# A change to a kernel

A Trainium2 kernel in raw Bass. Each change is traced through the code before it is run; then its result is given, and at the end why.

## The inputs

The reference program's inputs, by name, type and shape:

~~~text
L0_attn_x: float32 [1, 2048, 128]
L0_attn_ln_g: float32 [128]
L0_attn_ln_b: float32 [128]
L0_attn_w1_w: float32 [128, 128]
L0_attn_w1_b: float32 [128]
L0_attn_v1_w: float32 [128, 128]
L0_attn_v1_b: float32 [128]
L0_attn_w2_w: float32 [128, 128]
L0_attn_w2_b: float32 [128]
L0_attn_conv_w: float32 [128, 1, 3]
L0_attn_A_log: float32 [128, 16]
L0_attn_D_skip: float32 [128]
L0_attn_W_dt: float32 [128, 128]
L0_attn_b_dt: float32 [128]
L0_attn_W_B: float32 [128, 16]
L0_attn_W_C: float32 [128, 16]
L0_ffn_Wr: float32 [128, 8]
L0_ffn_br: float32 [8]
L0_ffn_W1: float32 [8, 128, 512]
L0_ffn_b1: float32 [8, 512]
L0_ffn_W2: float32 [8, 512, 128]
L0_ffn_b2: float32 [8, 128]
L0_c: float32 [1, 128]
L0_wmod: float32 [128, 768]
L1_attn_Wq: float32 [128, 128]
L1_attn_bq: float32 [128]
L1_attn_Wk: float32 [128, 128]
L1_attn_bk: float32 [128]
L1_attn_Wv: float32 [128, 128]
L1_attn_bv: float32 [128]
L1_attn_Wo: float32 [128, 128]
L1_attn_bo: float32 [128]
L1_ffn_router_w: float32 [8, 128]
L1_ffn_w1: float32 [8, 128, 512]
L1_ffn_w2: float32 [8, 512, 128]
L1_c: float32 [1, 128]
L1_wmod: float32 [128, 768]
~~~

## The kernel

This version passes the check below. Parts that the changes do not touch are left out, as marked.

~~~python
from contextlib import ExitStack
import numpy as np
import concourse.bass as bass
from concourse import mybir
F32 = mybir.dt.float32
BF16 = mybir.dt.bfloat16
ALU = mybir.AluOpType
ACT = mybir.ActivationFunctionType
AX = mybir.AxisListType
D = 128
L = 2048
C = 512
NC = L // C
TILES = L // 128
TPC = C // 128
# ... lines 16 to 26 left out
COLS = ["ln_g", "ln_b", "w1_b", "v1_b", "w2_b", "b_dt", "D_skip", "conv0", "conv1", "conv2",
        "c0", "c1", "bq", "bk", "bo", "part1", "part2"]
# ... lines 29 to 31 left out
MATS = ["mean", "ident", "w1", "v1", "w2", "W_dt", "W_BC", "WqT", "WkT", "WvT", "WoT", "group", "rotate", "bv_rows", "b2_rows"]
FIRST_MATS = 4
MAT = {n: i for i, n in enumerate(MATS)}
SA, CA, GA, SB, CB, GB = range(6)
NE = 8
# ... lines 37 to 41 left out
BLOCKS = 2 * L // 128 + NE - 1
# ... lines 43 to 48 left out
PLACE = ["earlier", "lane", "step", "block", "pair", "no_reset", "token", "spare", "expert", "first", "b1"]
PLACE_SIZE = {"earlier": 128, "lane": 128, "step": TILES, "block": BLOCKS, "pair": PAIRS, "no_reset": TILES * NE, "token": 1,
              "spare": BLOCKS, "expert": NE, "first": NE, "b1": HC * NE}
# ... lines 52 to 73 left out
def maxima_order():
    order = []
    for hf in range(2):
        for j in range(TPC):
            for c in range(NC):
                order += [(8 * hf + TPC * side + j, c, side) for side in range(2)]
    return order
PLAIN, APART, JOINED = range(3)
def joined_order():
    order = []
    for hf in range(2):
        for j in range(TPC):
            upper, lower = (8 * hf + TPC * side + j for side in range(2))
# ... lines 87 to 93 left out
READS = sum(kind != APART for *_, kind in MAXIMA)
def order_of(hs):
    return MAXIMA if hs else FIRST_MAXIMA
def reads(hs, p):
    before = SN + (SN + READS * (hs - 1) if hs else 0)
    return before + sum(kind != APART for *_, kind in order_of(hs)[:p])
# ... lines 100 to 105 left out
ROWS = 2 * SHIFT * TPC
# ... lines 107 to 111 left out
def build(nc, xT_in, cols_in, mats_in, wmod_in, bcsel_in, router_in, digits_in, cos_in, sin_in, spread_in, place_in, moe_in, out):
    with ExitStack() as ctx:
        def sb(name, shape, dt=F32):
            return ctx.enter_context(nc.sbuf_tensor(name, shape, dt))
# ... lines 116 to 120 left out
        psum = ctx.enter_context(nc.psum_tensor("psum", [128, 8, C], F32))
# ... lines 122 to 126 left out
        bcsel_f = sb("bcsel_f", [128, 2 * NS])
        bcsel = sb("bcsel", [128, 2 * NS], BF16)
        silu_c = sb("silu_c", [128, 2])
        mod = sb("mod", [128, 12])
        gate_sign = sb("gate_sign", [128, 4])
        gate_size = sb("gate_size", [128, 4])
# ... lines 133 to 138 stand in the diff
        ln_xc = sb("ln_xc", [128, L])
        ln_sq = sb("ln_sq", [128, 2, C])
        ln_std = sb("ln_std", [128, 2, TPC])
        ln_rstd = sb("ln_rstd", [128, 2, TPC])
        ln_xn = sb("ln_xn", [128, 2, C])
        def col(name):
            return cols[:, COL[name]:COL[name] + 1]
        def mat(name):
            return mats[:, MAT[name], :]
        def modc(layer, j):
            return mod[:, 6 * layer + j:6 * layer + j + 1]
# ... lines 150 to 161 left out
        thr_f = {n: sb(f"thr_{n}", [128, 1]) for n in ["count", "keep", "quota"]}
# ... lines 163 to 171 left out
        no_shift = sb("no_shift", [128, 2, TPC])
        max_parts = sb("max_parts", [128, 2, 2, SHIFT, TPC], BF16)
# ... lines 174 to 206 left out
        qkT = [attn_sb(n, [128, L]) for n in ("qT", "kT")]
        cosT = attn_sb("cosT", [128, L])
# ... lines 209 to 213 left out
        rope_cos = attn_sb("rope_cos", [128, 2, C])
# ... lines 215 to 219 left out
        apart_parts = rope_cos[:].rearrange("p a t -> p (a t)").bitcast(BF16)[:, 0:3 * C].rearrange("p (a t) -> p a t", a=3)
# ... lines 221 to 266 left out
        y_sum = sparse_sb("y_sum", [128, TILES, 128])
# ... lines 268 to 285 left out
        chunk_in = [sem(f"chunk_in{c}") for c in range(NC)]
# ... lines 287 to 293 left out
        constants_ready = sem("constants_ready")
        ln_in_ready = sem("ln_in_ready")
# ... lines 296 to 339 left out
        qk_ps, qk_raw, rot_ps = sem("qk_ps"), sem("qk_raw"), sem("rot_ps")
        tables_in = sem("tables_in")
        cos_ready, sin_ready, roped = sem("cos_ready"), sem("sin_ready"), sem("roped")
# ... lines 343 to 362 left out
        turned_ps, cols_ready, hidden_ps, hidden_ready, rows_ps, o_rows_ready = (
            sem(n) for n in ("turned_ps", "cols_ready", "hidden_ps", "hidden_ready", "rows_ps", "o_rows_ready"))
        put = [sem(f"put{k}") for k in range(OT_RING)]
        y_first, y_summed = sem("y_first"), sem("y_summed")
        logits_ready, exp_ready, route_step, shifted_ready = (sem(n) for n in ("logits_ready", "exp_ready", "route_step", "shifted_ready"))
        wide_ready, rep_ps, rep_ready, gates_final, gates_back, gates_ready, bias_ready = (
            sem(n) for n in ("wide_ready", "rep_ps", "rep_ready", "gates_final", "gates_back", "gates_ready", "bias_ready"))
# ... lines 370 to 376 stand in the diff
        def chunk(t, c):
            return t[:, c * C:(c + 1) * C]
        def half(t, hf):
            return t[:, hf * HALF:(hf + 1) * HALF]
        def side_rows(side):
            return slice(EXT * side, EXT * (side + 1))
# ... lines 383 to 404 left out
        def _(sp):
# ... lines 406 to 408 left out
            for c in range(NC):
                sp.dma_start(chunk(xT, c), chunk(xT_in, c)).then_inc(chunk_in[c], 16)
# ... lines 411 to 430 left out
            def attention():
                sp.wait_ge(ln_in_ready, 3 * NC)
                sp.dma_start(cosT[:], cos_in).then_inc(tables_in, 16)
                sp.dma_start(sinT[:], sin_in).then_inc(tables_in, 16)
                sp.dma_start(spread_sums[:], spread_in).then_inc(tables_in, 16)
# ... lines 436 to 453 left out
                def load_rows(h, u, hf, done):
# ... lines 455 to 457 left out
                    for side in range(2):
                        rows = rows_dram[hf, side * SHIFT * TPC:(side + 1) * SHIFT * TPC].rearrange("(s j) t -> s (j t)", j=TPC)
# ... lines 460 to 492 left out
            def sparse(layer):
                w1_in, w2_in = moe_in[layer]
                for c in range(NC):
                    sp.wait_ge(tok_copied, NC * layer + c + 1)
                    sp.dma_start(xtok_dram[c * C:(c + 1) * C].rearrange("(t p) d -> p t d", p=128),
                                 x_tok[:, c * TPC:(c + 1) * TPC, :]).then_inc(tok_stored, 16)
# ... lines 499 to 509 left out
                for c in range(NC):
                    for n in range(2):
                        rows = y_dram[n * L + c * C:n * L + (c + 1) * C].rearrange("(t p) d -> p t d", p=128)
                        sp.dma_start(y_in[:, n, c * TPC:(c + 1) * TPC, :], rows).then_inc(chunk_in[c], 16)
# ... lines 514 to 517 left out
            for c in range(NC):
                sp.wait_ge(ln_in_ready, 4 * NC + c + 1)
                sp.dma_start(chunk(out, c), chunk(xT, c)).then_inc(out_done, 16)
            sp.wait_ge(out_done, 16 * NC)
        @block.tensor
        def _(pe):
            mm = nc.tensor.matmul
            def modulation():
                pe.wait_ge(wmod_loaded, 16)
                pe.wait_ge(silu_c_ready, 1)
                for j in range(12):
                    i = mm(psum[:, 7, j:j + 1], wmod[:, j, :], silu_c[:, j // 6:j // 6 + 1],
                           start=True, stop=True)
                i.then_inc(mod_ps_ready, 1)
            def busy(space, count):
# ... lines 533 to 539 stand in the diff
                        pe.wait_ge(chunk_in[c], 16)
                    else:
                        pe.wait_ge(ln_in_ready, n - NC + 1)
                    if k > first:
                        pe.wait_ge(ln_xc_ready, n - NC + 1)
                    mm(psum[:, c, :], mat("mean"), chunk(sources[k - first], c), start=True, stop=True).then_inc(ln_mean_ready, 1)
                    if n == 1:
# ... lines 547 to 553 stand in the diff
                        pe.wait_ge(ln_xn_ready, n - NC + 1)
                    for t in range(TPC):
                        i = mm(psum[:, 4 + c, t:t + 1], ln_sq[:, c % 2, t * 128:(t + 1) * 128], mat("mean")[:, 0:1],
                               start=True, stop=True)
                    i.then_inc(ln_var_ready, 1)
                def spread_rstd(n):
                    c = n % NC
                    pe.wait_ge(ln_rstd_ready, n + 1)
                    for t in range(TPC):
                        i = mm(psum[:, 4 + c, t * 128:(t + 1) * 128],
                               ln_rstd[:, c % 2, t:t + 1].to_broadcast([128, 128]), mat("ident"), start=True, stop=True)
# ... lines 565 to 571 stand in the diff
                    logits(NC * first + NC - 1)
            def ssm_inputs():
                for c in range(NC):
                    pe.wait_ge(normed_ready, c + 1)
                    mm(psum[:, c, :], mat("w1"), chunk(normT, c), start=True, stop=True).then_inc(x1_v_ps, 1)
                    mm(psum[:, 4 + c, :], mat("v1"), chunk(normT, c), start=True, stop=True).then_inc(x1_v_ps, 1)
                pe.wait_ge(mats_loaded, 16)
                for c in range(NC):
                    pe.wait_ge(x1_ready, c + 1)
                    pe.wait_ge(v_ready, c + 1)
                    pe.wait_ge(u_ready, c + 1)
                    mm(psum[:, c, :], mat("W_dt"), chunk(uT, c), start=True, stop=True).then_inc(dt_bc_ps, 1)
                    mm(psum[:, 4 + c, :], mat("W_BC"), chunk(uT, c), start=True, stop=True).then_inc(dt_bc_ps, 1)
            def ssm_scan():
                def skip(hf):
                    if hf:
                        pe.wait_ge(yv_ready, hf)
                    for j in range(2):
                        mm(psum[:, Y_BANK + j, :], diag_skip[:], chunk(uT, 2 * hf + j),
                           start=True, stop=False, skip_group_check=True)
                def spread_c(n):
# ... lines 593 to 597 left out
                    for j in range(2):
                        at = hf * HALF + j * C
                        i = mm(psum[:, C_BANK + j, :], bcsel[:, NS + k:NS + k + 1].to_broadcast([128, 128]),
                               bc_parts[:, at:at + C], start=True, stop=True)
                    i.then_inc(c_bc_ready, 1)
                def add_y(n):
# ... lines 604 to 607 left out
                    for j in range(2):
                        i = mm(psum[:, Y_BANK + j, :], mat("ident"), ssm_g[:, n % 2, j * C:(j + 1) * C],
                               start=False, stop=n % NS == NS - 1, skip_group_check=True)
                    i.then_inc(y_added, 1)
                pe.wait_ge(bc_r1_ready, 2)
                pe.wait_ge(constants_ready, 6)
# ... lines 614 to 621 left out
            def ssm_out():
                for c in range(NC):
# ... lines 624 to 626 left out
                    mm(psum[:, c, :], mat("w2"), chunk(yvT, c), start=True, stop=True).then_inc(proj_ps, 1)
                busy(psum[:, 7, :], 10)
            def route(layer, c):
                done = (1 + 2 * layer) * NC
                if c == 0:
                    pe.wait_ge(router_loaded, 48)
                    pe.wait_ge(constants_ready, 4)
                pe.wait_ge(normed_ready, done + c + 1)
                for t in range(TPC * c, TPC * (c + 1)):
                    i = mm(psum[:, 4, t * NE:(t + 1) * NE], normT[:, t * 128:(t + 1) * 128], router_w[layer],
                           start=True, stop=True)
                if c == NC - 1:
                    i.then_inc(logits_ready, 1)
            def attention_inputs():
                done = 2 * NC
                pe.wait_ge(ln_xn_ready, 4 * NC)
                def project(m):
                    c, j = m // 2, m % 2
# ... lines 645 to 650 stand in the diff
                    pe.wait_ge(qk_raw, m + 1)
                    if m >= 2:
                        pe.wait_ge(sin_ready, m - 1)
                    mm(psum[:, 6 + j, :], mat("rotate"), chunk(qkT[j], c), start=True, stop=True).then_inc(rot_ps, 1)
                project(0)
                for m in range(2 * NC):
# ... lines 657 to 659 left out
                for t in range(TILES):
                    mm(psum[:, t // TPC, (t % TPC) * 128:(t % TPC + 1) * 128], normT[:, t * 128:(t + 1) * 128], mat("WvT"),
                       start=True, stop=True).then_inc(av_ps, 1)
            def attention():
                pe.wait_ge(constants_ready, 4)
                pe.wait_ge(roped, 2 * NC)
# ... lines 666 to 671 left out
                def ring(hs, u, p):
# ... lines 673 to 675 left out
                    elif hs:
                        free(hs - 1, max(q for q in range(SN) if ((u - 1) % UN + q) % RING == bank))
                    return psum[:, 4 + bank, :]
                def maxima(hs, u, p, turn=0):
                    qt, c, side, kind = order_of(hs)[p]
# ... lines 681 to 683 left out
                    if hs == 0 and p < DIRECT:
                        mm(bank, qkT[0][0:HD, qt * 128:(qt + 1) * 128], qkT[1][0:HD, c * C:(c + 1) * C],
                           start=True, stop=True).then_inc(s1_ps, 1)
                        return
                    at = qt // 8 * C + qt % TPC * 128
                    keys = L if kind == APART else c * C
                    mm(bank, q_stack[side_rows(side), u, 0, at:at + 128], k_stack[side_rows(side), u, keys:keys + C],
                       start=True, stop=True).then_inc(s1_ps, 1)
                def row(hs, hf, g, slot):
                    pe.wait_ge(max_parts_ready, hs * 2 + (hf + 3))
                    pe.wait_ge(p_ready, g + 1)
                    mm(psum[0:ROWS, 2 * slot, 0:128], max_parts[:, hf].rearrange("p d s j -> p (d s j)"), ident_b[:],
                       start=True, stop=True).then_inc(s2_ps, 1)
                def scores(u, kt, hf, slot, part, side):
                    k = (k_stack[:, u, :], k_ext[u // 2][:, u % 2, :])[part]
                    at = hf * C
                    return mm(psum[:, 2 * slot + side, :], k[side_rows(side), kt * 128:(kt + 1) * 128],
                              q_stack[side_rows(side), u, part, at:at + C], start=part == 0, stop=part == 1)
                def values(h, u, kt, rows):
# ... lines 703 to 706 left out
                    for j in range(NC):
                        i = mm(psum[32 * j:32 * j + VM, 7, :], v_head[:, u, kt, :], probs[:, kt % 4, j * C:(j + 1) * C],
                               start=kt == 0, stop=kt == KT - 1)
                    i.then_inc(pv_done, 1)
                def head(h, u, turn, following=NH):
# ... lines 712 to 716 left out
                    for kt in range(KT):
# ... lines 718 to 731 left out
                        elif h:
# ... lines 733 to 748 left out
            def attention_out():
# ... lines 750 to 752 left out
                for i in range(HD):
                    j = mm(banks(0, 4)[:, i * SPAN:(i + 1) * SPAN], spread_sums[:, i, :], sums[:], start=True, stop=True)
# ... lines 755 to 757 left out
                for c in range(NC):
                    pe.wait_ge(attn_ready, c + 1)
                    mm(psum[:, 4 + c, :], mat("WoT"), chunk(attnT, c), start=True, stop=True).then_inc(proj_ps, 1)
                busy(psum[:, 0, :], 10)
            def place(layer):
                for t in range(TILES):
                    i = mm(psum[:, t // TPC, t % TPC * 128:(t % TPC + 1) * 128], normT[:, t * 128:(t + 1) * 128], mat("ident"),
                           start=True, stop=True)
                    if t % TPC == TPC - 1:
# ... lines 767 to 769 left out
                mm(psum[:, 5, 0:TILES * NE], ones_b[:], hot, start=True, stop=True).then_inc(count_ps, 1)
                mm(psum[:, 6, 0:TILES * NE], tri_b[:], hot, start=True, stop=True).then_inc(count_ps, 1)
                busy(psum[:, 7, :], 16)
                pe.wait_ge(place_ready, PLACED[layer]["hot"])
                for q in range(PAIRS):
                    i = mm(psum[:, 7, 0:2 * BLOCKS], lane_hot[:, :, q], block_val[:, :, :, q].rearrange("p n b -> p (n b)"),
                           start=q == 0, stop=q == PAIRS - 1)
                i.then_inc(count_ps, 1)
            def spread_gates():
                pe.wait_ge(wide_ready, 1)
                pe.wait_ge(tok_copied, NC)
                for t in range(TILES):
# ... lines 782 to 787 stand in the diff
                    n = past + i
                    k = n % XG_RING
                    pe.wait_ge(got[k], 16 * (n // XG_RING + 1))
                    if n >= 2:
                        pe.wait_ge(cols_ready, n - 1)
                    mm(psum[:, 4 + n % 2, 0:128], x_got[:, k, :], mat("ident"), start=True, stop=True).then_inc(turned_ps, 1)
                def up(i):
# ... lines 795 to 800 left out
                    for hc in range(HC):
                        j = mm(psum[:, n % 3, hc * 128:(hc + 1) * 128], w1r[:, k, hc * 128:(hc + 1) * 128],
                               x_cols[:, n % COL_RING, :], start=True, stop=True)
                    j.then_inc(hidden_ps, 1)
                def down(i):
# ... lines 806 to 810 left out
                    for hc in range(HC):
                        j = mm(psum[:, 6 + n % 2, 0:128], hid[:, n % 2, hc, :], w2r[:, k, hc, :], start=hc == 0, stop=hc == HC - 1)
                    j.then_inc(rows_ps, 1)
                def count_round(rnd):
                    pe.wait_ge(thr_step, rnd * 5 + 4)
                    mm(psum[:, 3, 0:1], mat("group"), thr_f["keep"][:], start=True, stop=True).then_inc(thr_counted, 1)
                def gates_turned():
                    pe.wait_ge(gates_final, 1)
                    for t in range(TILES):
                        j = mm(psum[:, 3, t * NE:(t + 1) * NE], gate_valid[:, t * 128:(t + 1) * 128], placing("first"),
# ... lines 821 to 836 left out
                    if layer == 0 and i % 2 and i // 2 < ROUNDS:
                        count_round(i // 2)
                    if layer == 0 and i == GATES_TURNED:
                        gates_turned()
                if layer == 0:
                    pe.wait_ge(gates_ready, 2)
# ... lines 843 to 852 stand in the diff
            ssm_scan()
            ssm_out()
            layer_norms(2, xT, routed=0)
# ... lines 856 to 862 stand in the diff
            layer_norms(4, xT, routed=1)
            place(1)
            sparse(1)
# ... lines 866 to 871 stand in the diff
                f(silu_c[:], cols[:, COL["c0"]:COL["c0"] + 2], ACT.Silu).then_inc(silu_c_ready, 1)
            def layer_norms(first, *results):
                def square(n):
                    c = n % NC
                    act.wait_ge(ln_xc_ready, n + 1)
                    if n >= 2:
                        act.wait_ge(ln_var_ready, n - 1)
# ... lines 879 to 886 stand in the diff
                    f(ln_std[:, c % 2, :], psum[:, 4 + c, 0:TPC], ACT.Sqrt, bias=eps_col[:]).then_inc(ln_std_ready, 1)
                def scaled(n):
                    c = n % NC
                    dst, scale, bias, ready = results[n // NC - first]
                    if n == 0:
# ... lines 892 to 899 stand in the diff
                      bias=col("w1_b")).then_inc(x1_ready, 1)
                    act.wait_ge(x1_v_ps, 2 * c + 2)
                    f(chunk(vT, c), psum[:, 4 + c, :], ACT.Silu, bias=col("v1_b")).then_inc(v_ready, 1)
# ... lines 903 to 908 stand in the diff
                    act.wait_ge(dt_bc_ps, 4 * hf + 4)
                    f(half(bc_p1, hf), banks(4 + 2 * hf, 2), ACT.Identity).then_inc(bc_p1_ready, 1)
                f(expA[:], cols[:, A_LOG:A_LOG + NS], ACT.Exp).then_inc(expA_ready, 1)
                for hf in range(2):
                    act.wait_ge(dt_abs_ready, hf + 1)
                    f(half(dt_z, hf), half(dt_abs, hf), ACT.Exp, scale=-1.0).then_inc(dt_z_ready, 1)
                for hf in range(2):
                    act.wait_ge(dt_w_ready, hf + 1)
                    f(half(dt_ln, hf), half(dt_w, hf), ACT.Ln).then_inc(dt_ln_ready, 1)
                    f(half(dt_x, hf), banks(2 * hf, 2), ACT.Relu, bias=col("b_dt")).then_inc(dt_x_ready, 1)
            def ssm_scan():
                act.wait_ge(negA_ready, 1)
                act.wait_ge(dt_x_ready, 2)
                def decay(n):
# ... lines 923 to 925 left out
                    f(banks(DA_BANK + 2 * (n % 2), 2), half(dtT, hf), ACT.Exp, scale=negA[:, k:k + 1]).then_inc(dA_ready, 1)
                def keep(n):
                    f(ssm_carry[:, n:n + 1], ssm_h[n % 3][:, HALF - 1:HALF], ACT.Identity).then_inc(carry_done, 1)
                for n in range(2 * NS + 2):
                    if n >= 2:
                        act.wait_ge(scan_done, n - 1)
                    if 2 <= n < NS + 2:
                        keep(n - 2)
                    if n < 2 * NS:
                        decay(n)
                    if n == NS + 4:
# ... lines 937 to 944 stand in the diff
                    act.wait_ge(qk_ps, m + 1)
                    f(chunk(qkT[j], c), psum[:, 4 + j, :], ACT.Identity, bias=col(("bq", "bk")[j])).then_inc(qk_raw, 1)
                def hi(m):
                    c, j = m // 2, m % 2
                    act.wait_ge(roped, m + 1)
                    f(chunk(qk_parts[j][:, 0, :], c), chunk(qkT[j], c), ACT.Identity).then_inc(hi_ready, 1)
                def mid(m):
                    c, j = m // 2, m % 2
                    act.wait_ge(rest_ready, m + 1)
                    f(chunk(qk_parts[j][:, 1, :], c), qk_rest[:, m % 2, :], ACT.Identity).then_inc(mid_ready, 1)
# ... lines 955 to 960 left out
                        hi(m)
                    if m:
                        mid(m - 1)
            def attention():
                act.sem_inc(p_ready, 2)
# ... lines 966 to 971 stand in the diff
                def row(hs, hf, g, slot):
                    act.wait_ge(s2_ps, g + 1)
                    if hs:
                        act.wait_ge(rows_in[hf], hs * ROW_LOADS)
                    f(shift_rows[0:ROWS, hf, :], psum[0:ROWS, 2 * slot, 0:128], ACT.Identity).then_inc(p_ready, 1)
# ... lines 977 to 984 left out
                def exponentials(h, kt, hf, rows=True):
# ... lines 986 to 990 left out
                    f(probs[:, kt % 4, hf * HALF:(hf + 1) * HALF], banks(2 * slot, 2), ACT.Exp, scale=SCALE).then_inc(p_ready, 1)
# ... lines 992 to 1015 left out
            def place(layer):
                for c in range(NC):
                    act.wait_ge(tok_ps, NC * layer + c + 1)
                    f(x_tok[:, c * TPC:(c + 1) * TPC, :].rearrange("p t d -> p (t d)"), psum[:, c, :], ACT.Identity).then_inc(tok_copied, 1)
# ... lines 1020 to 1026 left out
            def silu_blocks():
                def columns(i):
                    act.wait_ge(turned_ps, i + 1)
# ... lines 1030 to 1041 left out
                for i in range(BLOCKS):
                    hidden(i)
                    for hc in range(HC):
                        j = f(hid[:, i % 2, hc, :], psum[:, i % 3, hc * 128:(hc + 1) * 128], ACT.Silu, bias=block_b1[:, i, hc:hc + 1])
# ... lines 1046 to 1051 left out
            def gelu_blocks():
                for n in range(BLOCKS, 2 * BLOCKS):
                    hidden(n)
                    f(hid[:, n % 2].rearrange("p h s -> p (h s)"), psum[:, n % 3, :], ACT.Gelu).then_inc(hidden_ready, 1)
            def weigh(layer):
                act.wait_ge(gates_ready, 2 * layer + 2)
                for t in range(TILES):
                    if t % TPC == 0:
                        act.wait_ge(chunk_in[t // TPC], 48 + 32 * layer)
                    f(y_sum[:, t, :], y_in[:, 0, t, :], ACT.Identity, scale=pair_gate[0][:, t:t + 1]).then_inc(y_first, 1)
            modulation()
            layer_norms(0, (h0T, modc(0, CA), modc(0, SA), ln_in_ready), (normT, col("ln_g"), col("ln_b"), normed_ready))
            ssm_inputs()
            ssm_scan()
            layer_norms(2, (normT, modc(0, CB), modc(0, SB), normed_ready))
# ... lines 1067 to 1071 left out
            layer_norms(3, (normT, modc(1, CA), modc(1, SA), normed_ready))
            attention_inputs()
            attention()
            layer_norms(4, (normT, modc(1, CB), modc(1, SB), normed_ready))
# ... lines 1076 to 1080 left out
        def _(pool):
# ... lines 1082 to 1086 left out
            def ssm_scan():
# ... lines 1088 to 1092 left out
                def second_half(step):
# ... lines 1094 to 1097 left out
                    elif step == 1:
# ... lines 1099 to 1114 left out
                    if n - 2 in POOL_G:
                        weigh(n - 2)
            def attention_inputs():
                pool.wait_ge(ln_in_ready, 3 * NC)
                g.memset(no_shift[:], 0.0).then_inc(pool_made, 1)
                g.memset(v_head[:], 0.0).then_inc(pool_made, 1)
# ... lines 1121 to 1133 stand in the diff
                    for n, t in enumerate(k_ext):
                        pool.wait_ge(stack_zeroed, 3)
                        if side or n:
                            pool.wait_ge(stacks_clear, 2 * side + n)
                        g.memset(t[EXT * side:EXT * side + SHIFT].bitcast(F32), TWO_MINUS_ONES).then_inc(stacks_clear, 1)
                pool.wait_ge(stacks_clear, 4)
                pool.wait_ge(roped, 2 * NC)
                g.tensor_tensor(key_apart, chunk(qkT[1], 0), chunk(qkT[1], 1), ALU.subtract).then_inc(apart_step, 1)
# ... lines 1142 to 1149 left out
            def attention():
# ... lines 1151 to 1154 left out
                def row_maxima(hs, hf):
# ... lines 1156 to 1160 left out
                    whole, (high, low) = row_max[:, tiles, 0].rearrange("p (d j) -> p d j", j=TPC), (max_parts[:, hf, :, n, :] for n in range(SHIFT))
# ... lines 1162 to 1173 left out
                g.tensor_scalar(xT[:], xT[:], gated_bo[:], None, ALU.add).then_inc(x_biased, 1)
                for h in range(NH):
                    head(h, h % UN, more=h + 2 < NH)
            def sparse(layer):
                past = layer * BLOCKS
                def get(i):
                    n = past + i
                    k = n % XG_RING
                    if n >= XG_RING:
                        pool.wait_ge(turned_ps, n - XG_RING + 1 + (TILES if i >= XG_RING and layer else 0))
# ... lines 1184 to 1211 left out
        def _(dve):
            v = nc.vector
            def constants():
                v.memset(eps_col[:], EPS).then_inc(constants_ready, 1)
                v.memset(x1pad[:, 0:1], 0.0).then_inc(constants_ready, 1)
                v.memset(x1pad[:, L + 1:L + 2], 0.0).then_inc(constants_ready, 1)
                dve.wait_ge(params_in, 48)
                v.tensor_copy(ident_b[:], mat("ident")).then_inc(constants_ready, 1)
                v.tensor_copy(bcsel[:], bcsel_f[:]).then_inc(constants_ready, 1)
                v.tensor_scalar(diag_skip[:], mat("ident"), col("D_skip"), None, ALU.mult).then_inc(constants_ready, 1)
            def modulation():
# ... lines 1223 to 1230 left out
                dve.wait_ge(mod_step, 3)
                v.tensor_scalar(sign, sign, -1.0, None, ALU.add).then_inc(mod_step, 1)
                dve.wait_ge(mod_step, 4)
                v.tensor_tensor(size, gates, sign, ALU.mult).then_inc(mod_step, 1)
                dve.wait_ge(mod_step, 5)
                v.scalar_tensor_tensor(gates, size, 0.25, sign, ALU.max, ALU.mult).then_inc(mod_step, 1)
# ... lines 1237 to 1243 stand in the diff
                    dve.wait_ge(x_biased, added + 1)
                    v.scalar_tensor_tensor(chunk(xT, c), psum[:, at, :], modc(added, GA), chunk(xT, c),
                                           ALU.mult, ALU.add).then_inc(ln_in_ready, 1)
                def centre(n):
                    c = n % NC
                    if added is not None and c + 2 < NC:
                        residual(c + 2)
                    dve.wait_ge(ln_mean_ready, n + 1)
                    if n // NC > first:
                        dve.wait_ge(ln_xn_ready, n - NC + 1)
                    v.tensor_tensor(chunk(ln_xc, c), chunk(sources[n // NC - first], c), psum[:, c, :], ALU.subtract).then_inc(ln_xc_ready, 1)
                    if n == 1:
                        modulation()
                def rstd(n):
                    c = n % NC
                    dve.wait_ge(ln_std_ready, n + 1)
                    if n >= 2:
                        dve.wait_ge(ln_bc_ready, n - 1)
                    v.reciprocal(ln_rstd[:, c % 2, :], ln_std[:, c % 2, :]).then_inc(ln_rstd_ready, 1)
                def normed(n):
                    c = n % NC
                    dve.wait_ge(ln_bc_ready, n + 1)
                    if n // NC <= 1 and 2 <= n < NC + 2:
                        dve.wait_ge(ln_in_ready, n - 1)
                    elif n >= 2:
                        dve.wait_ge(normed_ready, n - 1 - NC)
                    v.tensor_tensor(ln_xn[:, c % 2, :], chunk(ln_xc, c), psum[:, 4 + c, :], ALU.mult).then_inc(ln_xn_ready, 1)
# ... lines 1271 to 1277 stand in the diff
                    s, at = c % 2, c * C
                    dve.wait_ge(x1_ready, min(c + 2, NC))
                    v.tensor_scalar(conv_a[:, s, :], x1pad[:, at:at + C], col("conv0"), None, ALU.mult).then_inc(conv_step, 1)
                    dve.wait_ge(conv_step, 2 * c + 1)
                    v.scalar_tensor_tensor(conv_b[:, s, :], x1pad[:, at + 1:at + 1 + C], col("conv1"), conv_a[:, s, :],
                                           ALU.mult, ALU.add).then_inc(conv_step, 1)
                    dve.wait_ge(conv_step, 2 * c + 2)
                    v.scalar_tensor_tensor(chunk(conv_y, c), x1pad[:, at + 2:at + 2 + C], col("conv2"), conv_b[:, s, :],
                                           ALU.mult, ALU.add).then_inc(conv_ready, 1)
                for hf in range(2):
                    dve.wait_ge(bc_p1_ready, hf + 1)
                    v.scalar_tensor_tensor(half(bc_r1, hf), half(bc_p1, hf), col("part1"), banks(4 + 2 * hf, 2),
# ... lines 1290 to 1307 left out
                for hf in range(2):
                    dve.wait_ge(bc_p2_ready, hf + 1)
                    dve.wait_ge(bc_r1_ready, hf + 1)
                    v.scalar_tensor_tensor(half(bc_parts, hf), half(bc_p2, hf), col("part2"), half(bc_r1, hf),
# ... lines 1312 to 1356 left out
            def place(layer):
                logits = psum[:, 4, 0:TILES * NE].rearrange("p (t e) -> p t e", e=NE)
                if layer == 0:
                    dve.wait_ge(router_loaded, 48)
                    v.tensor_copy(tri_b[:], placing("earlier")).then_inc(place_ready, 1)
                    v.memset(ones_b[:], 1.0).then_inc(place_ready, 1)
                    dve.wait_ge(logits_ready, 1)
                    step(v.tensor_tensor(rt["logit"][:], logits, each(router_b), ALU.add))
                else:
                    dve.wait_ge(logits_ready, 2)
                    step(v.tensor_copy(rt["logit"][:], logits))
# ... lines 1368 to 1405 left out
                first = first_tile[:].unsqueeze(2).to_broadcast([128, NE, TILES])
                step(v.scalar_tensor_tensor(above[:], first, 128.0, running[:], ALU.mult, ALU.add))
# ... lines 1408 to 1442 left out
            def gelu_blocks():
                def columns(n):
                    dve.wait_ge(turned_ps, n + TILES + 1)
# ... lines 1446 to 1450 left out
                    dve.wait_ge(put[k], 16 * (n // OT_RING))
                    v.tensor_copy(o_rows[:, k, :], psum[:, 6 + n % 2, 0:128]).then_inc(o_rows_ready, 1)
                columns(BLOCKS)
                columns(BLOCKS + 1)
                for n in range(BLOCKS, 2 * BLOCKS):
# ... lines 1456 to 1477 stand in the diff
                for rnd in range(ROUNDS):
                    at = slice(rnd, rnd + 1)
                    dve.wait_ge(thr_step, rnd * 5 + 1)
                    v.tensor_tensor(thr["try"][:], thr["low"][:], digits[:, at], ALU.bitwise_or).then_inc(thr_step, 1)
                    dve.wait_ge(thr_step, rnd * 5 + 2)
                    v.tensor_scalar(gate_eq[:], gates_rep[:], thr["try"][:].bitcast(F32), None, ALU.is_ge,
                                    ALU.add, accum_out=thr_f["count"][:]).then_inc(thr_step, 1)
                    dve.wait_ge(thr_step, rnd * 5 + 3)
                    v.tensor_scalar(thr_f["keep"][:], thr_f["count"][:], CAP - 0.5, None, ALU.is_ge).then_inc(thr_step, 1)
                    dve.wait_ge(thr_counted, rnd + 1)
                    v.tensor_scalar(thr["add"][:], psum[:, 3, 0:1], -1.0, digit_size[:, at], ALU.add, ALU.mult).then_inc(thr_step, 1)
# ... lines 1489 to 1497 left out
                step(v.tensor_scalar(gate_eq[:], gates_rep[:], low, None, ALU.is_gt, ALU.add, accum_out=thr_f["count"][:]))
                step(v.tensor_scalar(thr_f["quota"][:], thr_f["count"][:], -1.0, float(CAP), ALU.mult, ALU.add))
# ... lines 1500 to 1506 left out
                kept = psum[:, 3, 0:TILES * NE].rearrange("p (t e) -> p t e", e=NE)
                for n in range(2):
                    step(v.tensor_tensor(chosen[:, n], masks[:, n], kept, ALU.mult))
                    v.tensor_reduce(pair_gate[n][:], chosen[:, n], AX.X, ALU.add).then_inc(gates_ready, 1)
            def attention_inputs():
# ... lines 1512 to 1517 stand in the diff
                    dve.wait_ge(cos_ready, m + 1)
                    v.tensor_tensor(chunk(qkT[j], c), rope_cos[:, m % 2, :], rope_sin[:, m % 2, :], ALU.add).then_inc(roped, 1)
                def rest(m):
                    c, j = m // 2, m % 2
                    if m >= 2:
                        dve.wait_ge(lo_ready, m - 1)
                    dve.wait_ge(hi_ready, m + 1)
                    dve.wait_ge(roped, m + 1)
                    v.tensor_tensor(qk_rest[:, m % 2, :], chunk(qkT[j], c), chunk(qk_parts[j][:, 0, :], c), ALU.subtract).then_inc(rest_ready, 1)
                def low(m):
# ... lines 1528 to 1530 left out
                    v.tensor_tensor(chunk(qk_parts[j][:, 2, :], c), qk_rest[:, m % 2, :], chunk(qk_parts[j][:, 1, :], c), ALU.subtract).then_inc(lo_ready, 1)
# ... lines 1532 to 1540 left out
                bv = mat("bv_rows").rearrange("p (h d) -> p h d", h=NH)
                for t in range(TILES):
                    dve.wait_ge(av_ps, TPC * (t // TPC) + TPC)
                    src = psum[:, t // TPC, (t % TPC) * 128:(t % TPC + 1) * 128].rearrange("p (h d) -> p h d", h=NH)
                    v.tensor_tensor(v_all[:, t, :, 0:HD], src, bv, ALU.add).then_inc(v_all_ready, 1)
            def attention():
# ... lines 1547 to 1554 left out
                def head(hs, u):
                    for p in range(SN):
                        qt, c, _, kind = order_of(hs)[p]
                        bank = psum[:, 4 + (u + p) % RING, :]
                        top = (tile_max if hs else first_max)[:, qt, c:c + 1]
                        if kind == JOINED:
# ... lines 1561 to 1565 left out
                        elif kind == PLAIN:
# ... lines 1567 to 1578 left out
                for c in range(NC):
                    dve.wait_ge(inv_ps, c + 1)
                    v.tensor_tensor(chunk(attnT, c), chunk(attnT, c), psum[:, c, :], ALU.mult).then_inc(attn_ready, 1)
            constants()
            layer_norms(0, xT, h0T)
            ssm_inputs()
            ssm_scan()
            layer_norms(2, xT, added=0)
            place(0)
# ... lines 1588 to 1595 stand in the diff
            place(1)
            gelu_blocks()
            combine(1)
def kernel(**inputs):
    import concourse.bacc as bacc
    from concourse.bass_utils import run_bass_kernel_spmd
    g = {k: np.ascontiguousarray(a) for k, a in inputs.items()}
    ident = np.eye(128, dtype=np.float32)
# ... lines 1604 to 1609 left out
    places = {
# ... lines 1611 to 1613 left out
        "expert": np.arange(NE)[None, :], "first": np.arange(128)[:, None] == REP * np.arange(NE)[None, :],
        "b1": g["L0_ffn_b1"].reshape(NE, HC, 128).transpose(2, 1, 0).reshape(128, HC * NE), "token": np.arange(1, 129)[:, None], "spare": 2 * L + 1 + 128 * np.arange(BLOCKS)[None, :] + np.arange(128)[:, None]}
    place = np.concatenate([np.broadcast_to(places[n].astype(np.float32), (128, PLACE_SIZE[n])) for n in PLACE], 1)
    vectors = {
# ... lines 1618 to 1620 left out
        "c0": g["L0_c"][0], "c1": g["L1_c"][0], "bq": g["L1_attn_bq"], "bk": g["L1_attn_bk"], "bo": g["L1_attn_bo"],
# ... lines 1622 to 1626 left out
    matrices = {
# ... lines 1628 to 1630 left out
        "ident": ident, "mean": np.full((128, 128), 1.0 / D, np.float32),
# ... lines 1632 to 1658 left out
    ins = {k: nc.dram_tensor(k, a.shape, mybir.dt.from_np(a.dtype), kind="ExternalInput").ap() for k, a in arrays.items()}
    moe_in = [[ins.pop(n) for n in e] for e in expert_arrays]
    out = nc.dram_tensor("outT", (128, L), F32, kind="ExternalOutput").ap()
# ... lines 1662 to 1664 left out
~~~

## The check

Each version is built for the chip and then run in the instruction-level simulator with its race detector on. The run must end, and the outputs must be finite and agree with the reference within bounds. A version can fail by a data race, a semaphore race, a deadlock, NaN or inf, wrong values, a read of memory that it has not written, or a refusal by the build. The simulator fills memory that was never written with NaN and refuses most reads of bytes that still belong to an earlier tile.

## Change 1, to the kernel above

~~~diff
--- before.py
+++ after.py
@@ -133,6 +133,7 @@
         gated_w2b = sb("gated_w2b", [128, 1])
         diag_skip = sb("diag_skip", [128, 128])
         eps_col = sb("eps_col", [128, 1])
+        table_out = sb("table_out", [128, 1])
         xT = sb("xT", [128, L])
         h0T = sb("h0T", [128, L])
         normT = sb("normT", [128, L])
@@ -370,7 +371,7 @@
         thr_step, thr_counted = sem("thr_step"), sem("thr_counted")
         block = ctx.enter_context(nc.Block())
         def ln_steps(first, count, *parts):
-            for s in range(NC * first, NC * (first + count) + 3):
+            for s in range(NC * first, NC * (first + count) + 6):
                 for part, behind in parts:
                     if NC * first <= s - behind < NC * (first + count):
                         part(s - behind)
@@ -533,7 +534,7 @@
                 wide = ident_b[:].unsqueeze(1).to_broadcast([128, space.shape[1] // 128, 128])
                 for _ in range(count):
                     mm(space.rearrange("p (a b) -> p a b", b=128), ident_b[:], wide, start=True, stop=True, skip_group_check=True)
-            def layer_norms(first, *sources, routed=None):
+            def layer_norms(first, *sources, routed=None, returned=None):
                 def mean(n):
                     k, c = n // NC, n % NC
                     if k == 0:
@@ -547,7 +548,7 @@
                         modulation()
                 def var(n):
                     c = n % NC
-                    if first and not (routed is not None and c >= 2):
+                    if returned is None and first and not (routed is not None and c >= 2):
                         busy(psum[:, 4 + c, 128:C], 2)
                     pe.wait_ge(ln_sq_ready, n + 1)
                     if n // NC > first:
@@ -565,7 +566,11 @@
                     i.then_inc(ln_bc_ready, 1)
                 def logits(n):
                     route(routed, n - NC * first)
-                if routed is None:
+                def back(n):
+                    turn_back(returned, n - NC * first)
+                if returned is not None:
+                    ln_steps(first, len(sources), (var, 3), (spread_rstd, 4), (back, 0), (mean, 1))
+                elif routed is None:
                     ln_steps(first, len(sources), (var, 2), (spread_rstd, 3), (mean, 0))
                 else:
                     ln_steps(first, len(sources), (var, 2), (spread_rstd, 3), (mean, 0), (logits, 4))
@@ -645,6 +650,7 @@
                     pe.wait_ge(normed_ready, done + c + 1)
                     if m >= 2:
                         pe.wait_ge(qk_raw, m - 1)
+                        pe.wait_ge(cos_ready, m - 1)
                     mm(psum[:, 4 + j, :], mat(("WqT", "WkT")[j]), chunk(normT, c), start=True, stop=True).then_inc(qk_ps, 1)
                 def rotate(m):
                     c, j = m // 2, m % 2
@@ -782,6 +788,11 @@
                     i = mm(psum[:, t // TPC, (t % TPC) * 128:(t % TPC + 1) * 128],
                            ln_xc[:, t * 128:(t + 1) * 128], mat("ident"), start=True, stop=True)
                 i.then_inc(rep_ps, 1)
+            def turn_back(layer, c):
+                for t in range(TPC * c, TPC * (c + 1)):
+                    pe.wait_ge(y_summed, TILES * layer + t + 1)
+                    mm(psum[:, c, t % TPC * 128:(t % TPC + 1) * 128], y_sum[:, t, :], mat("ident"),
+                       start=layer == 1, stop=True, skip_group_check=True).then_inc(turned_ps, 1)
             def sparse(layer):
                 past = layer * BLOCKS
                 def turn(i):
@@ -843,10 +854,9 @@
                     busy(psum[:, 0, :], 8)
                     for c in range(NC):
                         mm(psum[:, c, :], mat("b2_rows"), chunk(gate_valid, c), start=True, stop=False, skip_group_check=True)
-                for t in range(TILES):
-                    pe.wait_ge(y_summed, TILES * layer + t + 1)
-                    mm(psum[:, t // TPC, t % TPC * 128:(t % TPC + 1) * 128], y_sum[:, t, :], mat("ident"),
-                       start=layer == 1, stop=True, skip_group_check=True).then_inc(turned_ps, 1)
+                if layer == 1:
+                    for c in range(NC):
+                        turn_back(layer, c)
             pe.wait_ge(params_in, 48)
             layer_norms(0, xT, h0T)
             ssm_inputs()
@@ -856,7 +866,7 @@
             place(0)
             spread_gates()
             sparse(0)
-            layer_norms(3, xT)
+            layer_norms(3, xT, returned=0)
             attention_inputs()
             attention()
             attention_out()
@@ -866,6 +876,8 @@
         @block.scalar
         def _(act):
             f = nc.scalar.activation
+            def table(kind):
+                f(table_out[:], eps_col[:], kind)
             def modulation():
                 act.dma_start(wmod[:], wmod_in).then_inc(wmod_loaded, 16)
                 act.wait_ge(params_in, 48)
@@ -879,8 +891,6 @@
                     f(ln_sq[:, c % 2, :], chunk(ln_xc, c), ACT.Square).then_inc(ln_sq_ready, 1)
                 def std(n):
                     c = n % NC
-                    if n == 0:
-                        act.wait_ge(constants_ready, 1)
                     act.wait_ge(ln_var_ready, n + 1)
                     if n >= 2:
                         act.wait_ge(ln_rstd_ready, n - 1)
@@ -892,8 +902,12 @@
                         act.wait_ge(mod_ready, 2)
                     act.wait_ge(ln_xn_ready, n + 1)
                     f(chunk(dst, c), ln_xn[:, c % 2, :], ACT.Identity, scale=scale, bias=bias).then_inc(ready, 1)
+                if first == 0:
+                    act.wait_ge(constants_ready, 1)
+                table(ACT.Sqrt)
                 ln_steps(first, len(results), (square, 1), (std, 2), (scaled, 3))
             def ssm_inputs():
+                table(ACT.Silu)
                 for c in range(NC):
                     act.wait_ge(x1_v_ps, 2 * c + 1)
                     f(x1pad[:, 1 + c * C:1 + (c + 1) * C], psum[:, c, :], ACT.Identity,
@@ -903,6 +917,7 @@
                 for c in range(NC):
                     act.wait_ge(conv_ready, c + 1)
                     f(chunk(uT, c), chunk(conv_y, c), ACT.Silu).then_inc(u_ready, 1)
+                table(ACT.Exp)
                 for hf in range(2):
                     act.wait_ge(dt_bc_ps, 4 * hf + 3)
                     f(half(dt_abs, hf), banks(2 * hf, 2), ACT.Abs, bias=col("b_dt")).then_inc(dt_abs_ready, 1)
@@ -937,8 +952,10 @@
                         act.wait_ge(mod_ready, 2)
                         f(xT[:], xT[:], ACT.Identity, bias=gated_w2b[:]).then_inc(x_biased, 1)
             def route(layer):
+                table(ACT.Exp)
                 act.wait_ge(shifted_ready, layer + 1)
                 f(rt["prob"][:], rt["logit"][:], ACT.Exp).then_inc(exp_ready, 1)
+                table((ACT.Silu, ACT.Gelu)[layer])
             def attention_inputs():
                 def raw(m):
                     c, j = m // 2, m % 2
@@ -966,6 +983,7 @@
                 act.sem_inc(o_copied, 1)
                 for k in range(2):
                     act.sem_inc(o_stored[k], 16 * STORES)
+                table(ACT.Exp)
                 act.wait_ge(parts_stored, 96)
                 act.wait_ge(stacks_clear, 4)
                 load_k(act, 0, 0)
@@ -1121,13 +1139,6 @@
                 g.memset(v_all[:, :, :, HD:HD + 1], 1.0).then_inc(pool_made, 1)
                 g.memset(k_ext[0].bitcast(F32), 0.0).then_inc(stack_zeroed, 1)
                 g.memset(q_stack[:, :, 1, :].bitcast(F32), 0.0).then_inc(stack_zeroed, 1)
-                pool.wait_ge(tables_in, 48)
-                for m in range(2 * NC):
-                    c, j = m // 2, m % 2
-                    pool.wait_ge(qk_raw, m + 1)
-                    if m >= 2:
-                        pool.wait_ge(roped, m - 1)
-                    g.tensor_tensor(rope_cos[:, m % 2, :], chunk(qkT[j], c), chunk(cosT, c), ALU.mult).then_inc(cos_ready, 1)
                 pool.wait_ge(ln_xn_ready, 4 * NC)
                 g.memset(k_ext[1].bitcast(F32), 0.0).then_inc(stack_zeroed, 1)
                 for side in range(2):
@@ -1237,7 +1248,7 @@
                 dve.wait_ge(mod_step, 6)
                 v.tensor_tensor(gated_bo[:], col("bo"), modc(1, GA), ALU.mult).then_inc(mod_ready, 1)
                 v.tensor_tensor(gated_w2b[:], col("w2_b"), modc(0, GA), ALU.mult).then_inc(mod_ready, 1)
-            def layer_norms(first, *sources, added=None):
+            def layer_norms(first, *sources, added=None, combined=None):
                 def residual(c):
                     at = 4 * added + c
                     dve.wait_ge(proj_ps, NC * added + c + 1)
@@ -1271,7 +1282,14 @@
                 if added is not None:
                     residual(0)
                     residual(1)
-                ln_steps(first, len(sources), (normed, 3), (centre, 0), (rstd, 2))
+                if combined is None:
+                    ln_steps(first, len(sources), (normed, 3), (centre, 0), (rstd, 2))
+                    return
+                def total(n):
+                    total_rows(combined, n - NC * first)
+                def add(n):
+                    add_rows(combined, n - NC * first)
+                ln_steps(first, len(sources), (total, 0), (add, 1), (normed, 5), (centre, 2), (rstd, 4))
             def ssm_inputs():
                 dve.wait_ge(constants_ready, 3)
                 for c in range(NC):
@@ -1456,22 +1474,22 @@
                     if n + 2 < 2 * BLOCKS:
                         columns(n + 2)
                     rows(n)
-            def combine(layer):
-                def total(t):
+            def total_rows(layer, c):
+                for t in range(TPC * c, TPC * (c + 1)):
                     dve.wait_ge(y_first, TILES * layer + t + 1)
                     if t % TPC == 0:
-                        dve.wait_ge(chunk_in[t // TPC], 48 + 32 * layer)
+                        dve.wait_ge(chunk_in[c], 48 + 32 * layer)
                     v.scalar_tensor_tensor(y_sum[:, t, :], y_in[:, 1, t, :], pair_gate[1][:, t:t + 1], y_sum[:, t, :],
                                            ALU.mult, ALU.add).then_inc(y_summed, 1)
-                def add(c):
-                    dve.wait_ge(turned_ps, (BLOCKS + TILES) * layer + BLOCKS + TPC * (c + 1))
-                    v.scalar_tensor_tensor(chunk(xT, c), psum[:, c, :], modc(layer, GB), chunk(xT, c), ALU.mult, ALU.add).then_inc(ln_in_ready, 1)
+            def add_rows(layer, c):
+                dve.wait_ge(turned_ps, (BLOCKS + TILES) * layer + BLOCKS + TPC * (c + 1))
+                v.scalar_tensor_tensor(chunk(xT, c), psum[:, c, :], modc(layer, GB), chunk(xT, c), ALU.mult, ALU.add).then_inc(ln_in_ready, 1)
+            def combine(layer):
                 for c in range(NC + 1):
                     if c < NC:
-                        for t in range(TPC * c, TPC * (c + 1)):
-                            total(t)
+                        total_rows(layer, c)
                     if c:
-                        add(c - 1)
+                        add_rows(layer, c - 1)
             def keep_capacity():
                 dve.wait_ge(rep_ready, 1)
                 v.memset(thr["low"][:], 0).then_inc(thr_step, 1)
@@ -1512,6 +1530,11 @@
                 dve.wait_ge(tables_in, 48)
                 def rope(m):
                     c, j = m // 2, m % 2
+                    dve.wait_ge(qk_ps, m + 1)
+                    if m >= 2:
+                        dve.wait_ge(roped, m - 1)
+                    v.scalar_tensor_tensor(rope_cos[:, m % 2, :], psum[:, 4 + j, :], col(("bq", "bk")[j]), chunk(cosT, c),
+                                           ALU.add, ALU.mult).then_inc(cos_ready, 1)
                     dve.wait_ge(rot_ps, m + 1)
                     v.tensor_tensor(rope_sin[:, m % 2, :], psum[:, 6 + j, :], chunk(sinT, c), ALU.mult).then_inc(sin_ready, 1)
                     dve.wait_ge(sin_ready, m + 1)
@@ -1588,8 +1611,7 @@
             block_biases()
             keep_capacity()
             pair_gates()
-            combine(0)
-            layer_norms(3, xT)
+            layer_norms(3, xT, combined=0)
             attention_inputs()
             attention()
             layer_norms(4, xT, added=1)
~~~

### Trace

1. The hunks, in order.
   - SBUF gains `table_out` [128,1].
   - `ln_steps` gets tail 6 instead of 3.
   - PE `layer_norms` gets `returned`; `busy` is skipped then, and parts become (var,3), (spread_rstd,4), (back,0), (mean,1).
   - `project` gains a wait on `cos_ready`.
   - `turn_back` holds the old turning loop (banks 0–3, `turned_ps`); `sparse` keeps it for layer 1 only.
   - ACT gains `table(...)`; the `constants_ready` wait moves earlier.
   - Pool loses the rope cosine loop with its waits on `tables_in`, `qk_raw` and `roped`.
   - DVE `layer_norms` gets `combined`; `combine` splits into `total_rows` and `add_rows`; `rope` computes `rope_cos` from PSUM banks 4+j.
   - The calls for layer 3 change.

2. Tail 6. The guard `NC * first <= s - behind < NC * (first + count)` drops surplus trips. With first=3 and count=1, s runs 12..21; the largest delay is 5, so normed(15) falls at s=20. Nothing is cut off.

3. `table_out`. Each `f(table_out[:], eps_col[:], kind)` is SBUF to SBUF on ACT. `eps_col` is the first DVE memset, and `act.wait_ge(constants_ready, 1)` stands before the first `table(ACT.Sqrt)`. Nobody reads `table_out`. Its repeated writes all come from one queue; what orders them against each other is not traced here. The column is 4 bytes; no total can be formed.

4. Does the interleaved layer 3 deadlock?
   - s=12: DVE total(12) makes `y_summed` 1..4; PE back(0) writes bank 0 and takes `turned_ps` to BLOCKS+4.
   - s=13: DVE total(13), then add(0) waits BLOCKS+4 and makes `ln_in_ready` 9. PE back(1), then mean(12) waits 9.
   - s=14: DVE add(1), centre(12) after `ln_mean_ready` 13. PE back(2), mean(13).
   - s=15: PE var(12) waits `ln_sq_ready` 13, from square(12) after centre(12); then back(3). DVE total(15), add(2), centre(13).
   - s=16: DVE add(3) makes `ln_in_ready` 12, then centre(14), rstd(12). PE var(13), spread(12), mean(15).
   - s=17: DVE normed(12) after `ln_bc_ready` 13, centre(15), rstd(13).
   ACT's scaled(12) follows std(13), which needs var(13) at PE s=16, before normed(12). The last trip, normed(15) at s=20, waits `normed_ready` 10, given by scaled(13). No cycle.

5. Is bank c safe between back, add and mean? add(c) waits for all four matmuls; mean(c) waits `ln_in_ready` 9+c, which add(c) gives. For c=0, mean's start clears bits in bank 0 only by the skill's zero region, so the pending `b2_rows` sums in banks 1–3 stay. centre's read of xT after add on the same DVE passes through `ln_mean_ready`.

6. Buffers shared with later phases. SP and Pool start attention on `ln_in_ready` 3*NC = 12, still the last add, after every total and back. Pool's `memset(k_ext[1])` now follows only `ln_xn_ready` 16 instead of also the cosine loop. What `k_ext[1]` may overlay is left out; the retained wait covers the last DVE read of `ln_xc`. `key_apart` and the `apart_parts` alias still come after `roped` 2*NC.

7. Rope, first trip m=0, j=0. PE writes bank 4 and increments `qk_ps` to 1. DVE then runs `dve.wait_ge(qk_ps, m + 1)` and a `scalar_tensor_tensor` with `psum[:, 4 + j, :]`, column bq, and `chunk(cosT, c)`. One tensor input is in PSUM, the output is fp32 SBUF, and (q+bq)·cos matches the old arithmetic. `tables_in` 48 was waited for by DVE just above.

8. Write after read on banks 4 and 5. project(2) rewrites bank 4: it waits `qk_raw` 1 (ACT's read) and now `cos_ready` 1 (DVE's read). project(7) waits for 6 of each. Does this close a cycle? cos(m-2) comes first in rope(m-2) and needs `qk_ps` m-1 and, from m-2=2, `roped` m-3, both earlier work. The loop lines around it are left out, but printed dependencies point backwards. The `rope_cos` slot is reused after `roped` m-1, and its reader waits `cos_ready` m+1.

9. Can ACT and DVE read bank 4+j at once? ACT's raw is fully printed: `c, j = m // 2, m % 2`, then `act.wait_ge(qk_ps, m + 1)`, then the Identity from `psum[:, 4 + j, :]`. DVE's cosine waits for the same `qk_ps` m+1 and reads the same 512 columns on all 128 partitions. DVE's wait on `rot_ps`, which would imply `qk_raw` m+1, stands after the cosine read. ACT has no wait on `cos_ready`. At m=0 both may start on the same increment. Hence no semaphore orders the pair at m=0, nor at m=1. Before, Pool took its operand from `qkT` in SBUF after `qk_raw`, so only ACT read the bank.

10. Is a pair of reads harmless? The Trainium skill's PSUM page says no: a ScalarE read with a VectorE read on one bank × quadrant raises `PSUM_COLLISION`, and colliding readers mostly get wrong data. Both data values would be harmless to share in SBUF; the bank is what conflicts. The `cos_ready` wait in project protects against PE only.

11. Other readers. DVE's sine reads bank 6+j alone, after `rot_ps`. The layer-3 reads by std and normed of bank 4+c are separated by rstd and spread. The bias path and pair gates keep their orders: `y_first` depends on `gates_ready` 2 through ACT.

12. Weighing. The interleaving of combine and norm holds up. What remains is the unordered ACT/DVE access to banks 4 and 5 in the first two rope trips. It would count as a PSUM bank conflict if the check treats two reads as such; a detector that counts only pairs with a write would let it by. The forecast is a bank conflict, with real doubt on that point.

Verdict before the run: it fails with a data race (chance of passing: 45 in 100).

### Result

The version failed with a data race.

~~~text
PsumBankConflict: PSUM bank conflict (core 0): DVE READ(psum) and the earlier PE WRITE(psum) both use PSUM bank 4, partitions 0-31, and nothing orders them: the earlier instruction is PE instruction #296 and engine DVE is only synchronized with PE instructions through #292.
Prior Instruction I-2372 :  PE Matmult out=[dt.float32@psum_set+2168:[[4096, 128], [1, 8]]] in=[dt.float32@router_set:[[40, 128], [1, 8]], dt.float32@normT_set+1920:[[2048, 128], [1, 128]]] start_tensor_calc=True stop_tensor_calc=True tile_size=(128, 128) tile_position=(0, 0)  update:S[logits_ready]++1
Current Instruction I-14435 : DVE TensorTensor wait:S[logits_ready]>=1 out=[dt.float32@rt_logit_set:[[128, 128], [1, 128]]] in=[dt.float32@psum_set+2048:[[4096, 128], [1, 128]], dt.float32@router_set+24:[[40, 128], [0, 16], [1, 8]]] op=AluOpType.add  update:S[route_step]++1
~~~

## Why change 1 failed

Another version passed the same check. Against the failing version:

~~~diff
--- before.py
+++ after.py
@@ -1,4 +1,5 @@
 from contextlib import ExitStack
+import itertools
 import numpy as np
 import concourse.bass as bass
 from concourse import mybir
@@ -133,7 +134,7 @@
         gated_w2b = sb("gated_w2b", [128, 1])
         diag_skip = sb("diag_skip", [128, 128])
         eps_col = sb("eps_col", [128, 1])
-        table_out = sb("table_out", [128, 1])
+        table_out = sb("table_out", [128, 16])
         xT = sb("xT", [128, L])
         h0T = sb("h0T", [128, L])
         normT = sb("normT", [128, L])
@@ -574,7 +575,6 @@
                     ln_steps(first, len(sources), (var, 2), (spread_rstd, 3), (mean, 0))
                 else:
                     ln_steps(first, len(sources), (var, 2), (spread_rstd, 3), (mean, 0), (logits, 4))
-                    logits(NC * first + NC - 1)
             def ssm_inputs():
                 for c in range(NC):
                     pe.wait_ge(normed_ready, c + 1)
@@ -650,7 +650,6 @@
                     pe.wait_ge(normed_ready, done + c + 1)
                     if m >= 2:
                         pe.wait_ge(qk_raw, m - 1)
-                        pe.wait_ge(cos_ready, m - 1)
                     mm(psum[:, 4 + j, :], mat(("WqT", "WkT")[j]), chunk(normT, c), start=True, stop=True).then_inc(qk_ps, 1)
                 def rotate(m):
                     c, j = m // 2, m % 2
@@ -876,8 +875,10 @@
         @block.scalar
         def _(act):
             f = nc.scalar.activation
+            asked = itertools.count()
             def table(kind):
-                f(table_out[:], eps_col[:], kind)
+                k = next(asked)
+                f(table_out[:, k:k + 1], eps_col[:], kind)
             def modulation():
                 act.dma_start(wmod[:], wmod_in).then_inc(wmod_loaded, 16)
                 act.wait_ge(params_in, 48)
@@ -1530,11 +1531,10 @@
                 dve.wait_ge(tables_in, 48)
                 def rope(m):
                     c, j = m // 2, m % 2
-                    dve.wait_ge(qk_ps, m + 1)
+                    dve.wait_ge(qk_raw, m + 1)
                     if m >= 2:
                         dve.wait_ge(roped, m - 1)
-                    v.scalar_tensor_tensor(rope_cos[:, m % 2, :], psum[:, 4 + j, :], col(("bq", "bk")[j]), chunk(cosT, c),
-                                           ALU.add, ALU.mult).then_inc(cos_ready, 1)
+                    v.tensor_tensor(rope_cos[:, m % 2, :], chunk(qkT[j], c), chunk(cosT, c), ALU.mult).then_inc(cos_ready, 1)
                     dve.wait_ge(rot_ps, m + 1)
                     v.tensor_tensor(rope_sin[:, m % 2, :], psum[:, 6 + j, :], chunk(sinT, c), ALU.mult).then_inc(sin_ready, 1)
                     dve.wait_ge(sin_ready, m + 1)
~~~

The fault is a repeated last routing step. `ln_steps` went from `+ 3` to `+ 6`. With `first=2` and one source, s ran 8 to 14, so `(logits, 4)` reached n=10 only, and `logits(NC * first + NC - 1)` supplied n=11. Now s runs to 17: n=11 comes at s=15 and is issued again by that explicit line.

Each call of `route` with `c == NC - 1` writes four tiles (TPC) into bank 4 and then increments `logits_ready`. The first call ends at PE #292, which meets DVE's `dve.wait_ge(logits_ready, 1)`. The second call's four matmuls end at #296, at `psum_set+2168` (2048 + 15·8, t=15), after DVE may already read `psum_set+2048`. The deciding rule comes from the message: both use PSUM bank 4 and nothing orders them.

Hunk 3 deletes the explicit call. That cures the fault, since each routed layer then routes its last chunk (n=11, and n=19 for `first=4`) once and increments once.

A chip could be harmed: the Trainium skill's PSUM page has a TensorE write against a VectorE read in one bank and quadrant at the same time raise `PSUM_COLLISION`, mostly with wrong data read, though the rewritten logits are equal. Layer 0 would also lift `logits_ready` to 2, so `dve.wait_ge(logits_ready, 2)` could pass before layer 1 routes (not run).

The trace in hindsight. The outcome was reached by a wrong cause: step 9's ACT/DVE reads, where the message names a PE write and a DVE read of the router logits.

Step 2, "drops surplus trips", is false for `(logits, 4)`: s=15 now admits n=11, previously past the last s of 14, and the explicit call repeats it. Only layer 3 was run by hand.

Step 12, "What remains is the unordered ACT/DVE access", is false: the doubled routing also remains.

Step 9's co-read does stand in the failing code, but the result does not settle it; the run stopped earlier. The passing version does not have it: hunk 6 reads `chunk(qkT[j], c)` after `qk_raw`.

Steps 6 and 8 rested partly on left-out lines.

To carry over. When a shared stepping loop gets a longer tail, recount every caller's delayed part and look for an explicit call after the loop that made up the missing last trip; it now runs twice and doubles its writes and increments.
